# A change to a kernel

A Trainium2 kernel in raw Bass. Each change is traced through the code before it is run; then its result is given, and at the end why.

## The inputs

The reference program's inputs, by name, type and shape:

~~~text
x: float32 [4, 512, 128]
ctx_1024: float32 [4, 32, 128]
L0_xattn_wq: float32 [128, 128]
L0_xattn_bq: float32 [128]
L0_xattn_wk: float32 [128, 128]
L0_xattn_bk: float32 [128]
L0_xattn_wv: float32 [128, 128]
L0_xattn_bv: float32 [128]
L0_xattn_wo: float32 [128, 128]
L0_xattn_bo: float32 [128]
L0_ffn_Wr: float32 [128, 8]
L0_ffn_br: float32 [8]
L0_ffn_W_up: float32 [4, 128, 341]
L0_ffn_b_up: float32 [4, 341]
L0_ffn_W_down: float32 [8, 341, 128]
L0_ffn_b_down: float32 [8, 128]
L1_xattn_Wq: float32 [128, 128]
L1_xattn_Wkv: float32 [256, 128]
L1_xattn_Wout: float32 [128, 128]
L1_ffn_W1: float32 [8, 512, 128]
L1_ffn_b1: float32 [8, 512]
L1_ffn_W2: float32 [8, 128, 512]
L1_ffn_b2: float32 [8, 128]
~~~

## The kernel

This version passes the check below. Parts that the changes do not touch are left out, as marked.

~~~python
from contextlib import ExitStack
import numpy as np
import concourse.bass as bass
from concourse import mybir
B, SEQ, D = 4, 512, 128
KV = 32
P = 128
N_TOK = B * SEQ
TILES = N_TOK // P
TPB = SEQ // P
HEADS = (16, 8)
EXPERTS, GROUPS = 8, 4
# ... lines 13 to 19 left out
OT = INTER // P
TPG = TILES // GEMMS
BITS = 3
STEPS = 10
UPPER_STEPS = 4
FIRST_WIDE = 10
CANDS = (1 << BITS) - 1
ROW = D + EXPERTS
SLOT_B = 16
BELOW = (SLOT_B - 1) / 2
ROUND = 1.5 * 2.0 ** 27
EPS = 1e-5
# ... lines 32 to 38 stand in the diff
Y_OF = (0, 1, 2, 0, 1, 2)
DENSE_UPS = B * FT
ROUTED, SEARCHED = 3, 5
DENSE_EARLY = 7
DENSE_FIRST = TILES - TPB // 2
PARTS = 2
PER = SPARSE // PARTS
PART_ROWS = SLOT_B * PER
LN_EXP = "natural_log_exp_and_others"
F32, F32R = mybir.dt.float32, mybir.dt.float32r
BF16, F16 = mybir.dt.bfloat16, mybir.dt.float16
# ... lines 50 to 59 left out
C32, C32_W = columns(ident=P, head0=16, head1=8, four0=4, four1=4, bv=P, ones=P, vmask0=P, vmask1=P, expert=PART_ROWS, crow=8)
# ... lines 61 to 65 left out
class Chain:
    def __init__(self, engine, semaphore):
        self.engine, self.semaphore, self.count = engine, semaphore, 0
    def step(self, instruction):
        instruction.then_inc(self.semaphore, 1)
        self.count += 1
    def settle(self):
        self.engine.wait_ge(self.semaphore, self.count)
def build(nc, ins, out):
    with ExitStack() as ctx:
        def sb(name, shape, dt=F32):
            return ctx.enter_context(nc.sbuf_tensor(name, shape, dt))
        def sem(name):
            return ctx.enter_context(nc.semaphore(name))
        bank = [ctx.enter_context(nc.psum_tensor(f"bank{i}", [P, 512], F32)) for i in range(8)]
        TX = bank[0]
        ring = bank[1:4]
        score_bank = bank[4:6]
        ctx_bank, sum_bank = bank[6], bank[7]
        q1_bank = ctx_bank, sum_bank
# ... lines 86 to 91 stand in the diff
        y = [nc.dram_tensor(f"y{i}", [N_TOK, D], F32).ap() for i in range(Y_BUFFERS)]
        c32 = sb("c32", [P, C32_W])
        csm = sb("csm", [P, CSM_W], F16)
        ident_bf = sb("ident_bf", [P, P], BF16)
        c16 = sb("c16", [P, C16_W], F16)
        kbits = sb("kbits", [P, STEPS * 8], I32)
        csum = sb("csum", [P, CSUM_W])
        def k32(name):
            return c32[:, C32[name][0]:C32[name][1]]
        def ksm(name):
            return csm[:, CSM[name][0]:CSM[name][1]]
# ... lines 103 to 123 left out
        x_in = sb("x_in", [P, TILES, D])
        x_mid = sb("x_mid", [P, TILES, D])
        x_add = sb("x_add", [P, TILES, D])
        xn = sb("xn", [P, TILES, D])
        xn_t = sb("xn_t", [P, TILES, P])
        stats = sb("stats", [P, TILES, 6])
        moments = sb("moments", [P, TILES, 2])
        rstd = sb("rstd", [P, TILES])
        ln_a = sb("ln_a", [P, TILES])
# ... lines 133 to 194 left out
        y_back = (xn[:, :, :], probs_all[:, :, :].rearrange("p a n -> p (a n)").rearrange("p (t d) -> p t d", d=D))
        def y_last(b):
            if b == B - 1:
                return x_add[:, TPB * b:TPB * (b + 1), :]
            return w_up[:, :, :, :].rearrange("p g f d -> p (g f) d")[:, TPB * b:TPB * (b + 1), :]
        expert_out = xn_t[:, :, :].rearrange("p (e h) d -> p e h d", h=HALVES)
        zero = sb("zero", [P, D])
        table_probe = sb("table_probe", [P, 8])
        load = {n: sem(f"load_{n}") for n in (
            "x0", "x1", "x2", "x3", "c32", "c32_first", "csm", "late", "kbits", "w_att0", "att1", "b_row",
            "rope0", "csum", "ctx", "router", "experts", "ffn1")}
        dve_step = sem("dve_step")
# ... lines 207 to 213 stand in the diff
        xn_t_ready = [sem(f"xn_t_ready{n}") for n in range(4)]
        class Attention:
            def __init__(self, a):
                self.a, self.heads = a, HEADS[a]
                self.hg = self.heads // 4
                self.cols = 4 * D // self.heads
                self.k_bank = score_bank[1 - a]
                self.v_bank = (TX, ring[2])[a]
                self.scale = float(D // self.heads) ** -0.5
                if a == 0:
# ... lines 224 to 263 left out
        dense_psum, dense_added = sem("dense_psum"), sem("dense_added")
        rows_psum, rows_t_ready = sem("rows_psum"), sem("rows_t_ready")
        up_psum, hidden_ready = sem("up_psum"), sem("hidden_ready")
        down_psum, expert_ready = sem("down_psum"), sem("expert_ready")
        added = [sem(f"added{i}") for i in range(Y_BUFFERS)]
        y_whole = sem("y_whole")
        y_half = [sem(f"y_half{i}") for i in range(2)]
        y_loaded = [sem(f"y_loaded{b}") for b in range(B)]
        x2_ready = sem("x2_ready")
        c_psum, c_one_ready, cb_psum, c21_copied = (
            sem("c_psum"), sem("c_one_ready"), sem("cb_psum"), sem("c21_copied"))
        w21_psum, w21_ready = sem("w21_psum"), sem("w21_ready")
        x3c_ready = sem("x3c_ready")
        fin_psum, fin_copied, fin_pool, fin_ready = (
            sem("fin_psum"), sem("fin_copied"), sem("fin_pool"), sem("fin_ready"))
        stored = sem("stored")
        def counted_parts(s):
            cut = TILES // 2 if s < UPPER_STEPS else FIRST_WIDE
            return slice(0, cut), slice(cut, TILES)
        def tok(ap):
# ... lines 284 to 290 stand in the diff
        def wait_tokens_late(engine, n, b, j=TPB - 1):
            if b == B - 1:
                engine.wait_ge(xn_dve[n], j + 1)
            else:
                engine.wait_ge(xn_pool[n], b + 1)
        block = ctx.enter_context(nc.Block())
        @block.sync
        def _(sp):
            def get(dst, src, name):
                sp.dma_start(dst, src).then_inc(load[name], 16)
            def get_x(b):
                get(x_in[:, TPB * b:TPB * (b + 1), :], ins["x"][:, TPB * b:TPB * (b + 1), :], f"x{b}")
# ... lines 303 to 327 left out
            for b in range(B):
                span = slice(TPB * b, TPB * (b + 1))
                wait_tokens_late(sp, 1, b)
                sp.dma_start(tok(dispatch)[:, span, 0:D], xn[:, span, :]).then_inc(dispatched[0], 16)
            sp.wait_ge(weight_ready, 1)
            sp.dma_start(tok(dispatch)[:, :, D:ROW], weight[:, :, :]).then_inc(dispatched[1], 16)
            def wait_added(i):
                sp.wait_ge(added[i], 16 * HALVES * Y_OF.count(i))
            wait_added(0)
            sp.dma_start(y_back[0], tok(y[0])).then_inc(y_whole, 16)
# ... lines 338 to 340 left out
            def second(b):
                quarter(y_back[1][:, TPB * b:TPB * (b + 1), :], 1, b, y_half[b // 2])
# ... lines 343 to 348 left out
            for b in range(2):
                quarter(y_last(b), 2, b, y_loaded[b])
            for b in range(2, B):
                second(b)
            for b in range(2, B):
                quarter(y_last(b), 2, b, y_loaded[b])
            for b in range(B):
# ... lines 356 to 359 left out
                sp.dma_start(out[:, TPB * b:TPB * (b + 1), :], xn[:, TPB * b:TPB * (b + 1), :]).then_inc(stored, 16)
            sp.wait_ge(stored, 16 * B)
        def pe_transpose_context(pe, L):
            pe.wait_ge(load["ctx"], 16)
            pe.wait_ge(load["c32_first"], 16)
            nc.tensor.transpose(score_bank[0][:, 0:P], ctx_rows[:, :], k32("ident")).then_inc(L.ctx_psum, 1)
# ... lines 366 to 372 left out
        def pe_project_values(pe, L):
            for b in range(B):
                last = nc.tensor.matmul(L.v_bank[:, b * P:(b + 1) * P], ctx_t[:, b, :, :], w_att[L.a][:, W_V, :],
                                        start=True, stop=L.a == 1)
                if L.a == 0:
                    last = nc.tensor.matmul(L.v_bank[:, b * P:(b + 1) * P], k32("ones"), k32("bv"),
                                            start=False, stop=True)
            last.then_inc(L.v_psum, 1)
        def dve_rotate_keys(dve, chain, L):
# ... lines 382 to 387 left out
            if L.a == 0:
                chain.step(nc.vector.scalar_tensor_tensor(k_a[:, :, :], kp, b_col[:, 2:3], cos, ALU.add, ALU.mult))
                chain.step(nc.vector.scalar_tensor_tensor(k_b[:, :, :], ks, b_col[:, 3:4], sin, ALU.add, ALU.mult))
            else:
                chain.step(nc.vector.tensor_tensor(k_a[:, :, :], kp, cos, ALU.mult))
                chain.step(nc.vector.tensor_tensor(k_b[:, :, :], ks, sin, ALU.mult))
            chain.settle()
            nc.vector.tensor_tensor(k_rot[:, :, :], k_a[:, :, :], k_b[:, :, :], ALU.add).then_inc(L.k_rot_ready, 1)
# ... lines 396 to 399 left out
        def dve_values(dve, L):
# ... lines 401 to 403 left out
            mask = k32(f"vmask{L.a}")[:, None, :].to_broadcast([P, B, D])
            nc.vector.tensor_tensor(v_bd[:, :, :], vp, mask, ALU.mult).then_inc(L.v_bd_ready, 1)
        def four_heads(engine, L):
            o = k_bd[:, :, :].rearrange("p b (h k) -> p b h k", h=4)
            return engine.tensor_tensor(o, k_rot[:, :, None, :].to_broadcast([P, B, 4, KV]),
                                        k32(f"four{L.a}")[:, None, :, None].to_broadcast([P, B, 4, KV]), ALU.mult)
        def spread_keys(engine, L, b):
            o = k_bdr[:, b, 0:L.heads * KV].rearrange("p (h k) -> p h k", h=L.heads)
            return engine.tensor_tensor(o, k_rot[:, b:b + 1, :].to_broadcast([P, L.heads, KV]),
                                        k32(f"head{L.a}")[:, :, None].to_broadcast([P, L.heads, KV]), ALU.mult)
        def pe_transpose_tokens(pe, n, b, dst):
            for j in range(TPB):
                (wait_tokens_late if n % 2 else wait_tokens_early)(pe, n, b, j)
                last = nc.tensor.transpose(dst[:, j * P:(j + 1) * P], xn[:, TPB * b + j, :], k32("ident"))
# ... lines 418 to 426 left out
                pe.wait_ge(L.ring_read, u - 2)
            if L.a == 1 and u == use_q(L, 2):
                pe.wait_ge(w21_ready, ROUTED + 2)
            return ring[u % 3]
        def pe_project_q(pe, L, n, b):
            pe.wait_ge(xn_t_ready[n], b + 1)
            for i in range(2):
                q_product(L, b, i, pe_fill(pe, L, use_q(L, b) + i)).then_inc(L.ring_filled, 1)
        def q_product(L, b, i, dst):
            rhs = xn_t[:, TPB * b:TPB * (b + 1), :].rearrange("p j t -> p (j t)")
# ... lines 437 to 442 stand in the diff
            per = 512 // width
            dst = pe_fill(pe, L, use_max(L, b) + i)
            pe.wait_ge(L.qr_ready, b + 1)
            for k in range(per):
                j = i * per + k
                last = nc.tensor.matmul(dst[:, k * width:(k + 1) * width], q_tr[b % 2][:, j * P:(j + 1) * P],
                                        k_bdr[:, b, 0:width], start=True, stop=True)
            last.then_inc(L.ring_filled, 1)
        def pe_transpose_maxima(pe, L, n, b):
            rows_m = 2 * L.heads
# ... lines 453 to 455 left out
            mt = TX[:, :].bitcast(BF16)
# ... lines 457 to 459 left out
        def pe_scores(pe, L, b, g):
# ... lines 461 to 467 left out
            rows_g = slice(g * L.cols, (g + 1) * L.cols)
# ... lines 469 to 475 left out
        def pe_spread(pe, L, b):
            dst = last_sum if b == B - 1 else sum_bank
# ... lines 478 to 482 left out
        def act_spread(act, L, b):
# ... lines 484 to 486 left out
            nc.scalar.activation(recip[:, :], (last_sum if b == B - 1 else sum_bank)[:, :],
                                 ACT.Copy).then_inc(L.spread_ready, 1)
        def pe_values(pe, L, b):
# ... lines 490 to 492 left out
            for summing in (False, True):
                if summing:
                    dst = last_sum if last_batch else sum_bank
                    if 1 <= b < B - 1:
                        pe.wait_ge(L.resid_done, b)
                else:
                    dst = last_ctx if last_batch else ctx_bank
                    if 1 <= b < B - 1:
                        pe.wait_ge(L.att_ready, b)
                if summing:
                    pe.wait_ge(load["csum"], 16)
                    for g in range(L.hg):
                        for c in range(4):
                            last = nc.tensor.matmul(dst[32 * c:32 * c + 32, 0:P], ksum(f"sum{L.a}")[:, 32 * g:32 * g + 32],
                                                    probs[(L.hg * b + g) % 4][:, c * P:(c + 1) * P],
                                                    start=(g == 0), stop=(g == L.hg - 1), skip_group_check=True)
# ... lines 509 to 515 left out
        def pe_project_out(pe, L, b):
# ... lines 517 to 519 left out
            for j in range(TPB):
                last = nc.tensor.matmul(sum_bank[:, j * P:(j + 1) * P], att_t[b % 2][:, j * P:(j + 1) * P],
                                        w_att[L.a][:, W_O, :], start=True, stop=True)
            last.then_inc(L.out_psum, 1)
        def keep_clock(n, dst):
            for _ in range(n):
                nc.tensor.matmul(dst[:, :], ksm("ones"), ksm("neg0"), start=True, stop=True)
        def pe_attention(pe, L, n, aside, ramp=None, first_scores=None):
# ... lines 528 to 532 left out
            pe_transpose_tokens(pe, n, 0, TX)
            if L.a == 0:
                pe_project_keys(pe, L)
            pe_project_q(pe, L, n, 0)
            if L.a == 0:
                pe_project_values(pe, L)
                pe.wait_ge(load["csm"], 16)
                keep_clock(KEEP_VALUES, ctx_bank)
            if L.a == 1:
                ramp()
            keys_ready(0)
            for i in range(L.hg):
# ... lines 545 to 550 stand in the diff
            pe.wait_ge(L.v_bd_ready, 1)
            for b in range(B):
                pe_transpose_maxima(pe, L, n, b)
                if b == 0:
                    pe_project_q1(pe, L, n, 0)
                    for g in range(2):
                        pe_subtract_maxima(pe, L, 0, g)
                    pe_project_q1(pe, L, n, 1)
                    for g in range(2, L.hg):
                        pe_scores(pe, L, 0, g)
                    for g in range(2, L.hg):
# ... lines 562 to 564 left out
                    pe_transpose_tokens(pe, n, 2, TX)
# ... lines 566 to 583 left out
                if b == 1:
                    pe_transpose_tokens(pe, n, 3, TX)
# ... lines 586 to 589 left out
                else:
                    pe_transpose_tokens(pe, n + 1, b - 2, TX)
# ... lines 592 to 599 left out
            pe_transpose_tokens(pe, n + 1, 1, TX)
            if aside is not None:
                aside()
            pe_project_out(pe, L, B - 1)
        def act_tokens(act, n, b, src):
            act.wait_ge(xn_psum[n], b + 1)
            nc.scalar.activation(xn_t[:, TPB * b:TPB * (b + 1), :].rearrange("p j t -> p (j t)"), src[:, :],
                                 ACT.Copy).then_inc(xn_t_ready[n], 1)
        def act_attention(act, L, n, first_scores=None):
            def tokens(b):
                act_tokens(act, n, b, sum_bank if b == 1 else TX)
# ... lines 611 to 616 stand in the diff
            if L.a == 0:
                rounded_q(0)
# ... lines 619 to 624 stand in the diff
                act.wait_ge(L.m_psum, b + 1)
                nc.scalar.activation(m_t[b % 2][0:rows_m, :], TX[:, :].bitcast(BF16)[0:rows_m, 0:SEQ],
                                     ACT.Copy).then_inc(L.m_t_ready, 1)
                if b == 0:
                    act_rough(act, n, 2)
                if 1 <= b < B - 1:
                    rounded_q(b + 1)
                for g in range(L.hg):
                    v = L.hg * b + g
                    act.wait_ge(L.scores_ready, v + 1)
                    if v >= 4:
                        act.wait_ge(L.sum_ready, (v - 4) // L.hg + 1)
                    nc.scalar.activation(probs[v % 4][:, :], score_bank[v % 2][:, :], ACT.Exp,
                                         scale=L.scale).then_inc(L.probs_ready, 1)
# ... lines 639 to 648 left out
                elif b == B - 2:
                    act_tokens(act, n + 1, 0, TX)
# ... lines 651 to 653 left out
            act_tokens(act, n + 1, 1, TX)
            act_rough(act, n + 1, B - 2)
        def dve_attention(dve, chain, L, n, resid, early):
            cos, sin = rope[L.a][:, 0, :], rope[L.a][:, 1, :]
            def query(b):
# ... lines 659 to 661 left out
                for i, (dst, table) in enumerate(((q_a, cos), (q_b, sin))):
                    if b == 1:
                        src, filled, read, count = q1_bank[i], L.q1_psum, L.q1_read, i + 1
                    else:
                        src, filled, read, count = ring[(u + i) % 3], L.ring_filled, L.ring_read, u + i + 1
                    dve.wait_ge(filled, count)
                    if L.a == 0:
                        nc.vector.scalar_tensor_tensor(dst[:, :], src[:, :], b_col[:, i:i + 1], table,
                                                       ALU.add, ALU.mult).then_inc(read, 1)
                    else:
                        nc.vector.tensor_tensor(dst[:, :], src[:, :], table, ALU.mult).then_inc(read, 1)
                dve.wait_ge(read, count)
                nc.vector.tensor_tensor(q_t[b % 2][:, :], q_a[:, :], q_b[:, :], ALU.add).then_inc(L.q_ready, 1)
            def maximum(b):
                per = TPB // L.hg
                for i in range(L.hg):
                    if i == L.hg // 2 and b >= 2:
                        scale(b - 2)
# ... lines 680 to 687 left out
                chain.settle()
                nc.vector.tensor_tensor(lo, m_max[:, :, 0:L.heads], hi, ALU.subtract).then_inc(L.m_ready, 1)
            def invert(b):
                dve.wait_ge(L.sum_ready, b + 1)
                nc.vector.reciprocal(recip_few[:, :], (last_sum if b == B - 1 else sum_bank)[:, 0:P]).then_inc(L.recip_ready, 1)
            def scale(b):
                dve.wait_ge(L.spread_ready, b + 1)
                nc.vector.tensor_tensor(att_t[b % 2][:, :], (last_ctx if b == B - 1 else ctx_bank)[:, :], recip[:, :],
                                        ALU.mult).then_inc(L.att_ready, 1)
            def residual(b):
# ... lines 698 to 700 left out
                span = slice(TPB * b, TPB * (b + 1))
                nc.vector.tensor_tensor(x_mid[:, span, :].rearrange("p j d -> p (j d)"), sum_bank[:, :],
                                        resid[:, span, :].rearrange("p j d -> p (j d)"),
                                        ALU.add).then_inc(L.resid_done, 1)
# ... lines 705 to 713 left out
            for b in range(B):
                if b + 1 < B:
                    maximum(b + 1)
                else:
                    scale(b - 1)
# ... lines 719 to 727 left out
            scale(B - 1)
            residual(B - 1)
        def dve_moments(chain, n, x, b):
            for t in range(TPB * b, TPB * (b + 1)):
                chain.step(nc.vector.bn_stats(stats[:, t, :], x[:, t, :]))
            chain.settle()
            for t in range(TPB * b, TPB * (b + 1)):
                last = nc.vector.bn_aggr(moments[:, t, :], stats[:, t, :])
# ... lines 736 to 738 left out
        def act_rough(act, n, b):
            span = slice(TPB * b, TPB * (b + 1))
            act.wait_ge(moments_ready[n], b + 1)
            nc.scalar.activation(ln_s[:, span], moments[:, span, 1], ACT.Ln, bias=eps[:, 0:1]).then_inc(log_ready, 1)
            act.wait_ge(log_ready, rough_count(n, b))
            nc.scalar.activation(rstd[:, span], ln_s[:, span], ACT.Exp, scale=-0.5).then_inc(rough_ready, 1)
        def dve_refine(dve, chain, n, b, batches=1):
            span = slice(TPB * b, TPB * (b + batches))
            r, a, v = rstd[:, span], ln_a[:, span], ln_v[:, span]
            dve.wait_ge(moments_ready[n], b + batches)
            chain.step(nc.vector.tensor_scalar(v, moments[:, span, 1], EPS, None, ALU.add))
            dve.wait_ge(rough_ready, rough_count(n, b + batches - 1))
            chain.step(nc.vector.scalar_tensor_tensor(a, r, -0.5, r, ALU.mult, ALU.mult))
            chain.settle()
            chain.step(nc.vector.tensor_tensor(a, a, v, ALU.mult))
            chain.settle()
            chain.step(nc.vector.scalar_tensor_tensor(r, a, 1.5, r, ALU.add, ALU.mult))
            chain.settle()
        def dve_normalise(x, n, t):
            nc.vector.tensor_scalar(xn[:, t, :], x[:, t, :], moments[:, t, 0:1], rstd[:, t:t + 1],
                                    ALU.subtract, ALU.mult).then_inc(xn_dve[n], 1)
        def pool_refine(pool, chain, n, b):
            ops = nc.gpsimd
            span = slice(TPB * b, TPB * (b + 1))
            r, a, v = rstd[:, span], ln_a[:, span], ln_v[:, span]
            pool.wait_ge(moments_ready[n], b + 1)
            chain.step(ops.tensor_scalar(v, moments[:, span, 1], EPS, -0.5, ALU.add, ALU.mult))
            pool.wait_ge(rough_ready, rough_count(n, b))
            chain.step(ops.tensor_tensor(a, r, r, ALU.mult))
            chain.settle()
            chain.step(ops.tensor_tensor(a, a, v, ALU.mult))
            chain.settle()
            chain.step(ops.tensor_scalar(a, a, 1.5, None, ALU.add))
            chain.settle()
            chain.step(ops.tensor_tensor(r, r, a, ALU.mult))
            chain.settle()
        def pool_centre(x, span):
            return nc.gpsimd.tensor_tensor(xn[:, span, :], x[:, span, :],
                                           moments[:, span, 0:1].to_broadcast([P, TPB, D]), ALU.subtract)
        def pool_normalise(pool, chain, x, n, b):
# ... lines 779 to 781 left out
            span = slice(TPB * b, TPB * (b + 1))
            chain.step(pool_centre(x, span))
            chain.settle()
            nc.gpsimd.tensor_tensor(xn[:, span, :], xn[:, span, :], rstd[:, span][:, :, None].to_broadcast([P, TPB, D]),
                                    ALU.mult).then_inc(xn_pool[n], 1)
        @block.gpsimd
        def _(pool):
            chain = Chain(pool, pool_step)
            P_ = nc.gpsimd
            chain.step(P_.memset(m_t[0][:, :], 0.0))
            chain.step(P_.memset(eps[:, :], EPS))
            chain.step(P_.memset(picks[:, :, TILES, :], 0.0))
            chain.step(P_.memset(m_t[1][:, :], 0.0))
            for i in range(2):
                chain.settle()
                chain.step(P_.memset(hidden[i][BIAS_ROW:P, FT - 1, :], 1.0))
            chain.settle()
            P_.memset(zero[:, :], 0.0).then_inc(zeroed, 1)
            def keys(L):
                pool.wait_ge(L.k_rot_ready, 1)
                four_heads(P_, L).then_inc(L.k_bd_pool, 1)
                for b in range(B):
                    spread_keys(P_, L, b).then_inc(L.k_bd_pool, 1)
            pool.wait_ge(xn_dve[0], TPB)
            pool_normalise(pool, chain, x_in, 0, 1)
            pool.wait_ge(load["c32_first"], 16)
            pool.wait_ge(att[0].k_rot_ready, 1)
            four_heads(P_, att[0]).then_inc(att[0].k_bd_pool, 1)
            for b in range(1, B):
                if b > 1:
                    pool_normalise(pool, chain, x_in, 0, b)
                spread_keys(P_, att[0], b).then_inc(att[0].k_bd_pool, 1)
            pool.wait_ge(load["b_row"], 16)
            for b in range(B):
                P_.tensor_tensor(x_add[:, TPB * b:TPB * (b + 1), :], x_in[:, TPB * b:TPB * (b + 1), :],
                                 b_row[:, None, :].to_broadcast([P, TPB, D]), ALU.add).then_inc(bo_added, 1)
# ... lines 818 to 820 left out
            pool.wait_ge(xn_dve[1], TPB)
            keys(att[1])
            def gather(e):
# ... lines 824 to 828 left out
                for h in range(HALVES):
                    c = h * EXPERTS + e
                    P_.indirect_dma_start(
                        rows[:, e * HALVES + h, :], None, dispatch,
                        bass.IndirectOffsetOnAxis(ap=slot_token[:, c:c + 1].bitcast(U32), axis=0)).then_inc(gathered[e], 16)
            def add(e):
                pool.wait_ge(expert_ready, HALVES * (e + 1))
                earlier = Y_OF[:e].count(Y_OF[e])
                first = earlier == 0
                if first:
                    pool.wait_ge(y_init, 16 * Y_BUFFERS)
                else:
                    pool.wait_ge(added[Y_OF[e]], 16 * HALVES * earlier)
                for h in range(HALVES):
                    c = h * EXPERTS + e
                    P_.indirect_dma_start(
                        y[Y_OF[e]],
                        bass.IndirectOffsetOnAxis(ap=slot_token[:, c:c + 1].bitcast(U32), axis=0),
                        expert_out[:, e, h, :], None,
                        compute_op=ALU.bypass if first else ALU.add).then_inc(added[Y_OF[e]], 16)
            pool.wait_ge(att[1].k_bd_pool, 1 + B)
            for e in range(SPARSE):
# ... lines 851 to 864 stand in the diff
                P_.tensor_tensor(x_add[:, TPB * b:TPB * (b + 1), :].rearrange("p (g t) d -> p g t d", t=TPG),
                                 x_mid[:, TPB * b:TPB * (b + 1), :].rearrange("p (g t) d -> p g t d", t=TPG),
                                 c21[:, 2 * b:2 * b + 2, :][:, :, None, :].to_broadcast([P, 2, TPG, D]),
                                 ALU.add).then_inc(x3c_ready, 1)
            def final(b):
                span = slice(TPB * b, TPB * (b + 1))
                pool.wait_ge(fin_copied, b + 1)
                pool.wait_ge(x3c_ready, b + 1)
                P_.tensor_tensor(xn[:, span, :], xn[:, span, :], x_add[:, span, :], ALU.add).then_inc(fin_pool, 1)
            pool.wait_ge(c21_copied, 2)
            for half in range(2):
                chain.step(P_.tensor_tensor(c21[:, 4 * half:4 * half + 4, :], c21[:, 4 * half:4 * half + 4, :],
                                            b2b[:, 4 * half:4 * half + 4, :], ALU.add))
            chain.settle()
# ... lines 879 to 883 left out
            pool_centre(x_mid, slice(TPB * (B - 2), TPB * (B - 1))).then_inc(xn_pool[3], 1)
            add_bias(B - 2)
            final(0)
            pool.wait_ge(xn_dve[3], TPB)
# ... lines 888 to 890 left out
        def _(act):
            def get(dst, src, name):
                act.dma_start(dst, src).then_inc(load[name], 16)
# ... lines 894 to 905 left out
            nc.scalar.activation(
                ctx_t[:, :, :, :],
                score_bank[0][:, 0:P].rearrange("p (b k) -> p b k", b=B)[:, :, None, :].to_broadcast([P, B, 4, KV]),
                ACT.Copy).then_inc(att[0].ctx_t_ready, 1)
            act_tokens(act, 0, 0, TX)
            act_rough(act, 0, 1)
            nc.scalar.activation(ident_bf[:, :], k32("ident"), ACT.Copy).then_inc(ident_ready, 1)
            act_attention(act, att[0], 0)
            def combined(g):
                act.wait_ge(w21_psum, g + 1)
                nc.scalar.activation(w21[:, g, :], w21_bank[g][:, 0:D], ACT.Copy).then_inc(w21_ready, 1)
# ... lines 917 to 926 left out
            for u in range(DENSE_UPS):
# ... lines 928 to 930 left out
                nc.scalar.activation(mid(b, f)[0:n, :], dense_ring[u % 4][0:n, :], ACT.Silu,
                                     bias=b_up[0:n, DENSE_GROUP, f:f + 1]).then_inc(dense_mid, 1)
                if u == OT + SEARCHED - ROUTED + 1:
                    act.wait_ge(w21_psum, SEARCHED)
                    nc.scalar.activation(w21[:, ROUTED:SEARCHED, :].rearrange("p g d -> p (g d)"),
                                         score_bank[0][:, D:(SEARCHED - ROUTED + 1) * D], ACT.Copy).then_inc(w21_ready, 1)
                if f == FT - 1:
                    nc.scalar.activation(mid(b, f)[BIAS_ROW:P, :].rearrange("p (j t) -> p j t", j=TPB),
                                         k32("ones")[BIAS_ROW:P, None, :].to_broadcast([P - BIAS_ROW, TPB, P]),
                                         ACT.Copy).then_inc(mid_ones, 1)
            def copy_rows(e):
# ... lines 942 to 944 left out
                nc.scalar.activation(rows_t[e % 2][:, :], bank[e % 2][:, 0:CAP], ACT.Copy).then_inc(rows_t_ready, 1)
            copy_rows(0)
            for e in range(SPARSE):
# ... lines 948 to 953 left out
                for f in range(FT):
                    n = P if f < FT - 1 else F_LAST
                    nc.scalar.activation(hidden[e % 2][0:n, f, :], pair[f // 2][0:n, (f % 2) * CAP:(f % 2 + 1) * CAP],
                                         ACT.Silu, bias=b_up[0:n, e // 2, f:f + 1]).then_inc(hidden_ready, 1)
            nc.scalar.preload_act_table_set(LN_EXP)
            act.wait_ge(c_psum, 2)
            for g in range(GEMMS):
                half = g // 4
                nc.scalar.activation(c_one[half][:, g % 4, :], bank[4][:, half * D:(half + 1) * D], ACT.Copy,
                                     scale=k32("crow")[:, g:g + 1]).then_inc(c_one_ready, 1)
            for half in range(2):
                act.wait_ge(cb_psum, half + 1)
                nc.scalar.activation(c21[:, 4 * half:4 * half + 4, :].rearrange("p g d -> p (g d)"),
                                     (ring[2], score_bank[0])[half][:, :], ACT.Copy).then_inc(c21_copied, 1)
            act_rough(act, 2, 0)
            def last_combined():
                act.wait_ge(w21_psum, GEMMS)
                nc.scalar.activation(w21[:, SEARCHED:GEMMS, :].rearrange("p g d -> p (g d)"),
                                     ring[0][:, 0:(GEMMS - SEARCHED) * D], ACT.Copy).then_inc(w21_ready, 1)
            act_attention(act, att[1], 2, last_combined)
            for b in range(2):
                act.wait_ge(fin_psum, b + 1)
                nc.scalar.activation(xn[:, TPB * b:TPB * (b + 1), :].rearrange("p j d -> p (j d)"), fin_bank[b][:, :],
                                     ACT.Copy).then_inc(fin_copied, 1)
            for b, src in ((B - 2, TX), (B - 1, score_bank[1])):
                act_tokens(act, 3, b, src)
# ... lines 980 to 982 left out
        def _(dve):
            chain = Chain(dve, dve_step)
            V = nc.vector
            dve.wait_ge(load["x0"], 16)
            dve_moments(chain, 0, x_in, 0)
            dve_refine(dve, chain, 0, 0)
            for t in range(TPB):
                dve_normalise(x_in, 0, t)
            dve.wait_ge(load["x1"], 16)
            dve_moments(chain, 0, x_in, 1)
            dve_rotate_keys(dve, chain, att[0])
            def early0(step):
                if step == 0:
                    dve_first_keys(dve, att[0])
                elif step == 1:
                    dve_values(dve, att[0])
                else:
                    dve.wait_ge(load[f"x{step}"], 16)
                    dve_moments(chain, 0, x_in, step)
            dve_attention(dve, chain, att[0], 0, x_add, early0)
            dve_refine(dve, chain, 1, B - 1)
            for t in range(TILES - TPB, TILES):
                dve_normalise(x_mid, 1, t)
# ... lines 1006 to 1010 left out
            chain.step(V.tensor_copy(cand_hi.rearrange("p e k -> p k e"), step_bits(0)))
            chain.step(V.memset(hit_hi[0][:, :, 0:1], 0.0))
            dve.wait_ge(router_psum, 1)
            lp = bank[5][:, 0:TILES * EXPERTS].rearrange("p (t e) -> p t e", t=TILES)
            chain.step(V.tensor_reduce(l_max[:, :], lp, X_AXIS, ALU.max))
            chain.settle()
            V.tensor_tensor(logit[:, :, :], lp, l_max[:, :, None].to_broadcast([P, TILES, EXPERTS]),
                            ALU.subtract).then_inc(logit_ready, 1)
            dve.wait_ge(l_exp_ready, 1)
            chain.step(V.tensor_reduce(l_sum[:, :], l_exp[:, :, :], X_AXIS, ALU.add))
            chain.settle()
            chain.step(V.reciprocal(l_sum[:, :], l_sum[:, :]))
            chain.settle()
            V.tensor_tensor(weight[:, :, :], l_exp[:, :, :], l_sum[:, :, None].to_broadcast([P, TILES, EXPERTS]),
                            ALU.mult).then_inc(weight_ready, 1)
            dve.wait_ge(weight_ready, 1)
            chain.step(V.tensor_copy(weight_hi[:, :, :], weight[:, :, :].bitcast(BF16)[:, :, 1:2 * EXPERTS:2]))
            between = {1: lambda: dve_values(dve, att[1])}
            for s in range(STEPS):
# ... lines 1030 to 1035 left out
                if s > 0:
                    chain.step(V.tensor_tensor(tried_k, base.bitcast(bits_type).rearrange("p e o -> p o e")
                                               .to_broadcast([P, 8, EXPERTS]), step_bits(s), ALU.bitwise_or))
                chain.settle()
                cf = tried_k[:, 1:8, :].bitcast(value_type)
                for part in counted_parts(s):
                    n = part.stop - part.start
                    V.tensor_tensor(above[:, :, part, :],
# ... lines 1044 to 1050 left out
                chain.step(V.scalar_tensor_tensor(found[s % 2].rearrange("p e k -> p k e")[:, 1:8, :], cnt, float(CAP), cf,
                                                  ALU.is_ge, ALU.mult))
                chain.settle()
                chain.step(V.tensor_reduce(after[(s + 1) % 2][:, :, 0:1], found[s % 2][:, :, :], X_AXIS, ALU.max))
                chain.settle()
            limit = hit_w[STEPS % 2][:, :, 0:1].rearrange("p e o -> p o e").to_broadcast([P, TILES, EXPERTS])
            V.tensor_tensor(picks[:, 0, 0:TILES, :], weight[:, :, :], limit, ALU.is_gt).then_inc(picks_ready, 1)
            V.tensor_tensor(picks[:, 1, 0:TILES, :], weight[:, :, :], limit, ALU.is_equal).then_inc(picks_ready, 1)
            dve.wait_ge(picks_ready, 2)
            chain.step(V.tensor_scalar(pos_far[:, :, :, :], picks[:, :, 0:TILES, :], -4096.0, 4096.0 - BELOW, ALU.mult, ALU.add))
            chain.settle()
            dve.wait_ge(prefix_ready, 1)
            pre = bank[5][:, 0:2 * (TILES + 1) * EXPERTS].rearrange("p (k t e) -> p k t e", k=2, t=TILES + 1)
            chain.step(V.tensor_tensor(pos_k[:, :, :, :], pre[:, :, 0:TILES, :], pos_far[:, :, :, :], ALU.add))
            chain.settle()
            chain.step(V.tensor_tensor(pos_k[:, 1, :, :], pos_k[:, 1, :, :],
                                       pre[:, 0, TILES:TILES + 1, :].to_broadcast([P, TILES, EXPERTS]), ALU.add))
            chain.settle()
            chain.step(V.tensor_tensor(pos_a[:, :, :], pos_k[:, 0, :, :], pos_k[:, 1, :, :], ALU.min))
            chain.settle()
            chain.step(V.tensor_scalar(pos_h[:, 0, :, :], pos_a[:, :, :], ROUND, ROUND, ALU.add, ALU.subtract))
            chain.settle()
            chain.step(V.tensor_tensor(pos_h[:, 1, :, :], pos_a[:, :, :], pos_h[:, 0, :, :], ALU.subtract))
            chain.settle()
# ... lines 1075 to 1078 left out
            def onehot(dst, i, part):
                return V.tensor_tensor(dst[part],
                                       pos_h[:, i, :, PER * part:PER * (part + 1)][:, :, None, :]
                                       .to_broadcast([P, TILES, SLOT_B, PER]), digits[i], ALU.is_equal)
            def numbers(part):
                V.tensor_tensor(onehot_b[part], onehot_b[part], token, ALU.mult).then_inc(onehot_ready, 1)
            def own(part):
                dve.wait_ge(ids_place_psum, 2 * part + 1)
                V.tensor_tensor(ids[:, part, :], bank[6 - part][0:PART_ROWS, 0:PART_ROWS], k32("expert")[0:PART_ROWS, :],
                                ALU.mult).then_inc(ids_slots_ready, 1)
            def slots(part):
                dve.wait_ge(ids_place_psum, 2 * part + 2)
                V.tensor_copy(slot_token[:, :].rearrange("p (h e) -> p h e", h=HALVES)[:, :, PER * part:PER * (part + 1)],
# ... lines 1092 to 1094 left out
            chain.settle()
# ... lines 1096 to 1099 left out
            chain.settle()
# ... lines 1101 to 1103 left out
            chain.step(V.scalar_tensor_tensor(dense_gate[:, :, :], pos_a[:, :, SPARSE:], float(CAP) - BELOW - 0.5,
                                              weight[:, :, SPARSE:], ALU.is_lt, ALU.mult))
            own(1)
            slots(1)
            def dense_sum(i, b, base):
                dve.wait_ge(dense_psum, B * i + b + 1)
                for j in range(TPB):
                    t = TPB * b + j
                    V.scalar_tensor_tensor(x_in[:, t, :], dense_bank[i][b][:, j * D:(j + 1) * D], dense_gate[:, t, i:i + 1],
                                           base[:, t, :], ALU.mult, ALU.add).then_inc(dense_added, 1)
            def scale_rows(e):
                dve.wait_ge(down_psum, e + 1)
# ... lines 1116 to 1124 stand in the diff
            dve.wait_ge(dense_added, TILES)
            dense_sum(1, 0, x_in)
            for e in range(SPARSE - 1):
                scale_rows(e)
            dense_sum(1, 1, x_in)
            scale_rows(SPARSE - 1)
# ... lines 1131 to 1139 stand in the diff
                dve.wait_ge(y_loaded[b], 16)
                V.tensor_tensor(x_in[:, span, :], x_in[:, span, :], y_last(b), ALU.add).then_inc(x2_ready, 1)
                dve.wait_ge(x2_ready, b + 1)
                dve_moments(chain, 2, x_in, b)
            sum_up(0)
            dve_refine(dve, chain, 2, 0)
            for t in range(TPB):
                dve_normalise(x_in, 2, t)
            sum_up(1)
# ... lines 1149 to 1159 stand in the diff
            for t in range(TILES - TPB, TILES):
                V.tensor_scalar(xn[:, t, :], x_mid[:, t, :], moments[:, t, 0:1], None,
                                ALU.subtract).then_inc(xn_dve[3], 1)
            dve_refine(dve, chain, 3, B - 2, 2)
            for b in (B - 2, B - 1):
                dve.wait_ge(x3c_ready, b + 1)
                dve.wait_ge(fin_psum, b + 1)
                for j in range(TPB):
                    t = TPB * b + j
                    if b == B - 1 and j == TPB // 2:
                        dve.wait_ge(fin_psum, B + 1)
                    src = last_sum if b == B - 1 and j >= TPB // 2 else fin_bank[b]
                    V.scalar_tensor_tensor(xn[:, t, :], src[:, j * D:(j + 1) * D], rstd[:, t:t + 1],
                                           x_add[:, t, :], ALU.mult, ALU.add).then_inc(fin_ready, 1)
        @block.tensor
        def _(pe):
            def raise_clock(n):
                for _ in range(n):
                    nc.tensor.matmul(TX[:, 0:P], zero[:, :], zero[:, :], start=True, stop=True)
# ... lines 1179 to 1182 left out
            def combined_product(g, k):
                if g < ROUTED:
                    dst = w21_bank[g][:, 0:D]
                elif g < SEARCHED:
# ... lines 1187 to 1191 left out
                product = nc.tensor.matmul(dst, w1[:, g, k, :], w2t[:, g, k, :], start=(k == 0), stop=(k == OT - 1),
                                           skip_group_check=True)
                if k == OT - 1:
                    product.then_inc(w21_psum, 1)
# ... lines 1196 to 1225 left out
            def route(b):
                pe.wait_ge(xn_t_ready[1], b + 1)
                for t in range(TPB * b, TPB * (b + 1)):
                    last = nc.tensor.matmul(bank[5][:, t * EXPERTS:(t + 1) * EXPERTS], xn_t[:, t, :], wr[:, 0:EXPERTS],
                                            start=False, stop=True, skip_group_check=True)
                return last
            def route_first():
                pe.wait_ge(load["router"], 32)
                nc.tensor.matmul(bank[5][:, 0:TILES * EXPERTS], k32("ones"), br[:, :], start=True, stop=True,
                                 skip_group_check=True)
# ... lines 1236 to 1241 left out
            keep_clock(KEEP_ROUTER, bank[4])
# ... lines 1243 to 1249 left out
            def bias_rows(half):
                for k in range(OT):
                    for q in range(4):
                        g = 4 * half + q
                        last = nc.tensor.matmul(bank[4][32 * q:32 * q + 32, half * D:(half + 1) * D], b1c[:, k, :],
                                                w2t[:, g, k, :], start=(k == 0), stop=(k == OT - 1),
                                                skip_group_check=True)
                last.then_inc(c_psum, 1)
            def bias_everywhere(half):
                pe.wait_ge(c_one_ready, 4 * (half + 1))
                nc.tensor.matmul((ring[2], score_bank[0])[half][:, :], k32("ones"),
                                 c_one[half].rearrange("p g d -> p (g d)"),
                                 start=True, stop=True).then_inc(cb_psum, 1)
            for s in range(STEPS):
# ... lines 1264 to 1273 left out
                elif s < OT + 2:
# ... lines 1275 to 1281 left out
            for t in range(TILES):
                last = nc.tensor.matmul(pre[:, :, t + 1:TILES + 1, :], ksm("ones"),
                                        picks[:, :, t:t + 1, :].to_broadcast([P, 2, TILES - t, EXPERTS]),
                                        start=False, stop=True, skip_group_check=True)
# ... lines 1286 to 1314 left out
            def transpose_rows(e):
# ... lines 1316 to 1318 left out
                for h in range(HALVES):
                    last = nc.tensor.transpose(bank[e % 2][:, h * P:(h + 1) * P], rows[:, e * HALVES + h, 0:D],
                                               k32("ident"))
# ... lines 1322 to 1356 left out
                    for t in range(TPB // 2, TPB):
                        dense_down(1, t)
                if e == 1:
                    pe.wait_ge(dense_added, TILES + TPB)
                if e == SPARSE - 1:
                    dense_down_batch(1, 1)
                down(e)
            for b in range(2, B):
                dense_down_batch(1, b)
            for half in range(2):
# ... lines 1367 to 1379 stand in the diff
                if b == 1:
                    pe.wait_ge(att[1].att_ready, B - 1)
                for j in range(TPB):
                    t = TPB * b + j
                    dst = last_sum if b == B - 1 and j >= TPB // 2 else fin_bank[b]
                    last = nc.tensor.matmul(dst[:, j * D:(j + 1) * D], xn_t[:, t, :], w21[:, t // TPG, :],
                                            start=True, stop=True)
                    if j == TPB - 1 or (b == B - 1 and j == TPB // 2 - 1):
                        last.then_inc(fin_psum, 1)
            def last_combined():
                pe.wait_ge(att[1].ring_read, use_max(att[1], 0) + 2)
# ... lines 1391 to 1394 left out
            pe_transpose_tokens(pe, 3, B - 2, TX)
# ... lines 1396 to 1415 left out
def _constants():
# ... lines 1417 to 1422 left out
    put(c32, C32, "ident", np.eye(P))
# ... lines 1424 to 1503 left out
~~~

## The check

Each version is built for the chip and then run in the instruction-level simulator with its race detector on. The run must end, and the outputs must be finite and agree with the reference within bounds. A version can fail by a data race, a semaphore race, a deadlock, NaN or inf, wrong values, a read of memory that it has not written, or a refusal by the build. The simulator fills memory that was never written with NaN and refuses most reads of bytes that still belong to an earlier tile. The race detector takes semaphore waits and drains, with what follows from them, as order. Queue order serves between TensorE's matmuls and transposes, except in the row-tile case below; on another engine it does not order a compute instruction's write after an earlier compute instruction's read, whatever the distance. It also counts as data races, when nothing orders them, two engines on one PSUM bank and 32-partition quadrant, reads included; two matmuls from different row tiles of one tiling mode into one bank and quadrant; and two Pool instructions in which different Q7 cores both read or both write the same 16 partitions, the cores being counted from each operand's start partition. A wait on an engine's compute instruction covers its earlier compute instructions. Most reads of SBUF or PSUM bytes last written under another tensor's name are refused, padding included.

## Change 1, to the kernel above

~~~diff
--- before.py
+++ after.py
@@ -32,7 +32,7 @@
 WARM0 = 6, 4
 KEEP_VALUES = 7
 KEEP_ROUTER = 2
-KEEP_BACK = 4, 6, 8
+KEEP_BACK = 4, 4
 Y_BUFFERS = 3
 SPARSE = EXPERTS - 2
 DENSE_GROUP = SPARSE // 2
@@ -86,6 +86,7 @@
         last_ctx, last_sum = ring[0], ring[1]
         w21_bank = TX, ring[2], score_bank[0]
         fin_bank = ring[2], ctx_bank, score_bank[0], ring[0]
+        back_bank = sum_bank, ctx_bank
         dense_ring = bank[0], bank[1], bank[6], bank[7]
         dense_bank = (bank[3], bank[4], bank[0], bank[7]), (bank[7], bank[2], bank[0], bank[1])
         dispatch = nc.dram_tensor("dispatch_rows", [N_TOK, ROW], F32).ap()
@@ -207,7 +208,9 @@
         pool_step = sem("pool_step")
         zeroed = sem("zeroed")
         moments_ready = [sem(f"moments_ready{n}") for n in range(4)]
-        log_ready, rough_ready, sum_pool = sem("log_ready"), sem("rough_ready"), sem("sum_pool")
+        log_ready, rough_ready = sem("log_ready"), sem("rough_ready")
+        x_first, back_psum, back_copied = sem("x_first"), sem("back_psum"), sem("back_copied")
+        root_ready, xn_act = sem("root_ready"), sem("xn_act")
         xn_dve = [sem(f"xn_dve{n}") for n in range(4)]
         xn_pool = [sem(f"xn_pool{n}") for n in range(4)]
         xn_psum = [sem(f"xn_psum{n}") for n in range(4)]
@@ -284,7 +287,9 @@
             return ap.rearrange("(p t) d -> p t d", t=TILES)
         def wait_tokens_early(engine, n, b, j=TPB - 1):
             on_dve = 1 + n // 2
-            if b < on_dve:
+            if n == 2 and b == 1:
+                engine.wait_ge(xn_act, j + 1)
+            elif b < on_dve:
                 engine.wait_ge(xn_dve[n], TPB * b + j + 1)
             else:
                 engine.wait_ge(xn_pool[n], b + 1 - on_dve)
@@ -437,6 +442,8 @@
             return nc.tensor.matmul(dst[:, :], w_att[L.a][:, (W_Q, W_QS)[i], :], rhs, start=True, stop=True)
         def pe_project_q1(pe, L, n, i):
             pe.wait_ge(xn_t_ready[n], 2)
+            if L.a == 1 and i == 0:
+                pe.wait_ge(back_copied, 2)
             q_product(L, 1, i, q1_bank[i]).then_inc(L.q1_psum, 1)
         def pe_max_scores(pe, L, b, i):
             width = L.heads * KV
@@ -545,6 +552,8 @@
                 pe_max_scores(pe, L, 0, i)
             for g in range(2):
                 pe_scores(pe, L, 0, g)
+            if L.a == 1:
+                pe.wait_ge(back_copied, 1)
             pe_transpose_tokens(pe, n, 1, sum_bank)
             pe.wait_ge(load["csm"], 16)
             pe.wait_ge(ident_ready, 1)
@@ -611,6 +620,15 @@
             def rounded_q(b):
                 act.wait_ge(L.q_ready, b + 1)
                 nc.scalar.activation(q_tr[b % 2][:, :], q_t[b % 2][:, :], ACT.Copy).then_inc(L.qr_ready, 1)
+            def copy_back(b):
+                act.wait_ge(back_psum, b - 1)
+                nc.scalar.activation(x_in[:, TPB * b:TPB * (b + 1), :].rearrange("p j d -> p (j d)"), back_bank[b - 2][:, :],
+                                     ACT.Copy).then_inc(back_copied, 1)
+            def normalise():
+                act.wait_ge(root_ready, 1)
+                for t in range(TPB, 2 * TPB):
+                    nc.scalar.activation(xn[:, t, :], x_in[:, t, :], ACT.Identity, bias=ln_a[:, t:t + 1],
+                                         scale=rstd[:, t:t + 1]).then_inc(xn_act, 1)
             if L.a == 1:
                 tokens(0)
                 act_rough(act, n, 1)
@@ -619,6 +637,9 @@
                 tokens(1)
             else:
                 rounded_q(0)
+                copy_back(2)
+                normalise()
+                copy_back(3)
                 tokens(1)
             for b in range(B):
                 rows_m = 2 * L.heads
@@ -851,14 +872,6 @@
                 gather(e)
             for e in range(SPARSE):
                 add(e)
-            pool.wait_ge(xn_dve[2], TPB)
-            for b in range(2, B):
-                span = slice(TPB * b, TPB * (b + 1))
-                pool.wait_ge(y_half[1], 32)
-                chain.step(P_.tensor_tensor(x_in[:, span, :], x_in[:, span, :], y_back[1][:, span, :], ALU.add))
-                chain.settle()
-                pool.wait_ge(y_loaded[b], 16)
-                P_.tensor_tensor(x_in[:, span, :], x_in[:, span, :], y_last(b), ALU.add).then_inc(sum_pool, 1)
             for b in range(2, B):
                 pool_normalise(pool, chain, x_in, 2, b)
             def add_bias(b):
@@ -1116,9 +1129,6 @@
                 for h in range(HALVES):
                     V.tensor_scalar(expert_out[:, e, h, :], bank[6 + e % 2][:, h * D:(h + 1) * D],
                                     rows[:, e * HALVES + h, D + e:D + e + 1], None, ALU.mult).then_inc(expert_ready, 1)
-            def add_back(i, ready, count, span):
-                dve.wait_ge(ready, count)
-                chain.step(V.tensor_tensor(x_in[:, span, :], x_in[:, span, :], y_back[i][:, span, :], ALU.add))
             chain.settle()
             for b in range(B):
                 dense_sum(0, b, x_mid)
@@ -1131,9 +1141,12 @@
             dense_sum(1, 2, x_in)
             dense_sum(1, 3, x_in)
             dve.wait_ge(dense_added, 2 * TILES)
-            add_back(0, y_whole, 16, slice(0, TILES))
-            chain.settle()
-            add_back(1, y_half[0], 32, slice(0, TILES // 2))
+            dve.wait_ge(y_whole, 16)
+            V.tensor_tensor(x_in[:, :, :], x_in[:, :, :], y_back[0], ALU.add).then_inc(x_first, 1)
+            dve.wait_ge(x_first, 1)
+            dve.wait_ge(y_half[0], 32)
+            span = slice(0, TILES // 2)
+            chain.step(V.tensor_tensor(x_in[:, span, :], x_in[:, span, :], y_back[1][:, span, :], ALU.add))
             chain.settle()
             def sum_up(b):
                 span = slice(TPB * b, TPB * (b + 1))
@@ -1149,11 +1162,12 @@
             def early2(step):
                 if step == 1:
                     dve_refine(dve, chain, 2, 1)
-                    for t in range(TPB, 2 * TPB):
-                        dve_normalise(x_in, 2, t)
+                    span = slice(TPB, 2 * TPB)
+                    V.scalar_tensor_tensor(ln_a[:, span], moments[:, span, 0], -1.0, rstd[:, span], ALU.mult,
+                                           ALU.mult).then_inc(root_ready, 1)
                 elif step >= 2:
                     b = step
-                    dve.wait_ge(sum_pool, b - 1)
+                    dve.wait_ge(back_copied, b - 1)
                     dve_moments(chain, 2, x_in, b)
             dve_attention(dve, chain, att[1], 2, x_in, early2)
             dve.wait_ge(moments_ready[3], B)
@@ -1367,13 +1381,28 @@
                 bias_rows(half)
             for half in range(2):
                 bias_everywhere(half)
+            def back_sum(b, src, first=False):
+                nc.tensor.matmul(back_bank[b - 2][:, :], k32("ident"),
+                                 src[:, TPB * b:TPB * (b + 1), :].rearrange("p j d -> p (j d)"),
+                                 start=first, stop=False, skip_group_check=True)
             pe.wait_ge(expert_ready, HALVES * SPARSE)
             keep_clock(KEEP_BACK[0], ctx_bank)
-            pe.wait_ge(y_half[0], 32)
-            keep_clock(KEEP_BACK[1], ctx_bank)
-            pe.wait_ge(y_loaded[0], 16)
-            keep_clock(KEEP_BACK[2], ctx_bank)
+            pe.wait_ge(x_first, 1)
+            for b in range(2, B):
+                back_sum(b, x_in, first=True)
+            keep_clock(KEEP_BACK[1], TX)
+            pe.wait_ge(y_half[1], 32)
+            for b in range(2, B):
+                back_sum(b, y_back[1])
+            def last_sums():
+                for b in range(2, B):
+                    pe.wait_ge(y_loaded[b], 16)
+                    product = nc.tensor.matmul(back_bank[b - 2][:, :], k32("ident"),
+                                               y_last(b).rearrange("p j d -> p (j d)"), start=False, stop=True,
+                                               skip_group_check=True)
+                    product.then_inc(back_psum, 1)
             def ramp():
+                last_sums()
                 pe.wait_ge(c21_copied, 2)
             def combined_ffn(b):
                 pe.wait_ge(xn_t_ready[3], b + 1)
~~~

### Trace

1. Hunks in order.
- KEEP_BACK becomes two counts, 4 and 4.
- `back_bank = sum_bank, ctx_bank`, that is banks 7 and 6.
- `sum_pool` goes; `x_first`, `back_psum`, `back_copied`, `root_ready` and `xn_act` arrive.
- `wait_tokens_early` uses `xn_act` for n=2, b=1.
- `pe_project_q1` (a=1, i=0) waits `back_copied` 2; `pe_attention` (a=1) waits `back_copied` 1 before the batch 1 transposes.
- ACT gains `copy_back(2)`, `normalise()` and `copy_back(3)` between `rounded_q(0)` and `tokens(1)`.
- Pool loses its sums over x_in batches 2 and 3 and four waits.
- DVE replaces `add_back` and the batch 1 normalise.
- PE accumulates x_in, y_back[1] and y_last through the identity.

2. Banks 6 and 7 before `back_sum`. The last readers before it are `scale_rows` (banks 6 and 7) and `dense_sum` (`dense_bank[0][3]` and `dense_bank[1][0]` are bank 7). PE waits `expert_ready` for 12, then `x_first` for 1. The `x_first` instruction follows `dve.wait_ge(dense_added, 2 * TILES)`, so all 32 dense reads are complete. `keep_clock(4, ctx_bank)` runs after `expert_ready`, when the bank 6 rows have been read. Both banks are free.

3. `keep_clock(KEEP_BACK[1], TX)` is a new write into bank 0. Its last DVE reader is `dense_bank[1][2]`, covered by `x_first`. The printed ACT readers of bank 0 after attention 0 are the dense ring, the copied rows and w21, all upstream of the dense and expert results. The c21 copies use bank 3 and bank 4, not bank 0. The next write there, the n=2 b=0 transpose, is on PE itself.

4. Accumulation. For b=2: x_in with start=True into bank 7, y_back[1] with start=False, then y_last(2) with start=False. For b=3 the same in bank 6. Does anything clear the has_written bits in between? PE issues the TX transposes and `pe_project_q` into the ring (banks 1 to 3), then `ramp()` at once. The `keep_clock` into ctx_bank inside `pe_attention` is under `L.a == 0`. The Trainium skill's PSUM page limits a start to its own bank and quadrants, so the sums stand. Each output is 512 fp32, one bank; K=128; SBUF operands are legal. The result is x_in+y1+y2, where x_in already holds y0.

5. Operands. x_in batches 2 and 3 are written by the `x_first` instruction; the following DVE add touches tiles 0 to 7 only. `y_half[1]` takes two quarters, b=2 and 3, giving 32. `y_loaded[2]` and `y_loaded[3]` each reach 16. These are views under the names the DMAs write. The declarations of probs_all and w_up are left out. Both already receive F32 dram data from the sync queue, and the skill's DMA page lets that path make no cast, which points to F32.

6. DVE in-place sum: `x_first` reads xn and x_in, then `dve.wait_ge(x_first, 1)` precedes the second add and the later normalise writes into xn. The read-before-write on DVE is therefore ordered by a wait, not by the queue. The `chain.step` add is settled before `sum_up(0)`.

7. `copy_back(2)` waits `back_psum` 1 and reads bank 7, while PE may write bank 6 for b=3, another bank. `copy_back(3)` waits 2. Its x_in writes follow PE's `back_sum` reads, since a wait on the last product covers earlier PE instructions, and follow DVE's write through `x_first`.

8. Reuse of the banks. `pe_transpose_tokens(pe, n, 1, sum_bank)` comes after `back_copied` 1. `q_product` i=0 into ctx_bank comes after `back_copied` 2. i=1 into sum_bank comes after `xn_t_ready[2]` ≥ 2, that is after `tokens(1)` read it. No collision is left.

9. `normalise()`. DVE computes ln_a = moments0 * -1.0 * rstd after `dve_refine`, whose last step is settled, so neither the overwrite of ln_a nor the rstd read is open. ACT computes rstd*x - mean*rstd, the same value as (x-mean)*rstd. The scale and bias are [P,1] operands. Identity is a filler function found in every table set. The xn batch 1 write follows DVE's read in `x_first` through `root_ready`. Four increments meet waits for 1, 2, 3, 4. No printed wait needs `xn_dve[2]` above 4.

10. Later overwrites of rstd and ln_a batch 1 for n=3 wait on `moments_ready[3]`, behind residual results, behind PE's use of xn_act=4. That closes ACT's reads too.

11. Removed Pool waits: `xn_dve[2]`, `y_half[1]`, `y_loaded[b]` and its chain. Pool now goes straight to `pool_normalise` for n=2; `pool_refine` waits `moments_ready[2]` b+1, which DVE signals after `back_copied` b-1. That orders Pool's x_in read after ACT's copy and its xn write after `x_first`. Lines 779 to 781, which hold the start of `pool_normalise`, are left out. `add_bias(3)` overwrites x_add, read by PE as y_last(3); it reads x_mid batch 3, a product of residual(3), far after PE's last sum.

12. probs_all: ACT's Exp writes wait `scores_ready`, issued by PE after both y_back[1] products. DVE's read of the first half precedes its own q work, on which those scores depend.

13. Deadlock? PE: q(0) product, `last_sums`, max scores, scores 0 and 1, then `back_copied` 1. ACT: tokens(0), rough(1), `rounded_q(0)` from DVE query(0), `copy_back(2)`, `root_ready` from early2(1), `copy_back(3)`, tokens(1). DVE early2(2) needs `back_copied` 1, early2(3) needs 2. Max scores need `qr_ready` 1, issued before `copy_back`. A cycle would need early2(2) ahead of query(0), or early2(1) behind query(1); lines 705 to 713 are left out. With query(0) before the later early steps the chain runs through. `act_rough(n, 2)` needs `moments_ready[2]`=3, which comes from early2(2) and not from ACT's later work.

14. SP side: PE now stops for `y_half[1]` and y_loaded[2..3] before scores. The printed SP order is y_last(0), y_last(1), second(2), second(3), y_last(2), y_last(3), all before the output stores. Their sources are the scatters, finished without attention 1. Nothing visible makes them wait on PE's new position.

15. Weighing: no fault is found. The riskiest new access is reuse of banks 6 and 7 around the copies, closed by `pe.wait_ge(back_copied, 1)` and `pe.wait_ge(back_copied, 2)`. The remaining doubt is the hidden DVE order around the early steps. The forecast is a pass.

Verdict before the run: it passes the check (chance of passing: 84 in 100).

### Result

The version passed the check.

## Why change 1 passed

A near version failed with a data race:

~~~text
PsumBankConflict: PSUM bank conflict (core 0): PE WRITE(bank0) and the earlier DVE READ(bank0) both use PSUM bank 0, partitions 0-31, and nothing orders them: the earlier instruction is DVE instruction #253 and engine PE is only synchronized with DVE instructions through #249.
[cut]
~~~

From that version to this one:

~~~diff
--- before.py
+++ after.py
@@ -1387,5 +1387,5 @@
                                  start=first, stop=False, skip_group_check=True)
             pe.wait_ge(expert_ready, HALVES * SPARSE)
-            keep_clock(KEEP_BACK[0], TX)
+            keep_clock(KEEP_BACK[0], ctx_bank)
             pe.wait_ge(x_first, 1)
             for b in range(2, B):
~~~

The easiest place to break is the first clock filler, placed before the wait on `x_first`. `pe.wait_ge(expert_ready, HALVES * SPARSE)` asks for 12, reached by the last `scale_rows(5)` instruction. On DVE that call is followed by `dense_sum(1, 2, x_in)` and `dense_sum(1, 3, x_in)`, which read `dense_bank[1][2]` = bank 0 and `dense_bank[1][3]` = bank 1. At 12, nothing orders those reads before PE.

The near version wrote `TX`, bank 0, at that point. The message says PE is synchronized with DVE only through #249 while #253 reads bank 0. The gap of four fits the four reads of `dense_sum(1, 2, x_in)`, so #249 is likely the last `scale_rows(5)` instruction; the message does not name the source lines.

This version writes `ctx_bank`, bank 6. Its last DVE reads are in `scale_rows(4)`, inside the count of 12, and neither later dense sum uses it. The second filler may use `TX` because it follows `pe.wait_ge(x_first, 1)`, and the `x_first` instruction follows `dve.wait_ge(dense_added, 2 * TILES)`, a wait for 32.

The deciding rule, two engines on one bank and quadrant needing an order, comes from the message and the Trainium skill's PSUM page. The `KEEP_BACK` fillers of the kernel before the change also used `ctx_bank`.

On a chip. No chip run of this version is shown, and a pass in the simulator leaves that open.

The trace in hindsight. The forecast was right. Steps 2 and 3 decided it: bank 6 after `expert_ready` reaches 12, and `TX` only after `x_first`. The trace did not say that 12 leaves the bank 0 reads of `dense_sum(1, 2, x_in)` open, which is what the near version hit. Step 13 rested on left-out lines for the DVE order of the early steps, and steps 5 and 11 on left-out declarations and the start of `pool_normalise`. The pass settles the deadlock doubt and the two others for the simulator only. The trace named no fault.

To carry over. When filler matmuls are placed or retargeted between waits, list the last reader of the target PSUM bank and check that the wait already taken counts that reader, not merely an earlier instruction on the same engine.
